# A change to a kernel

A Trainium2 kernel in raw Bass. Each change is traced through the code before it is run; then its result is given, and at the end why.

## The inputs

The reference program's inputs, by name, type and shape:

~~~text
x: float32 [2, 512, 128]
ctx_1024: float32 [2, 32, 128]
mask_BxSxS2_bf0: bool [2, 512, 32]
mask_BxS2_bf0: bool [2, 32]
mask_Bx1xSxS2_if1: int32 [2, 1, 512, 32]
L0_attn_qkv_w: float32 [384, 128]
L0_attn_qkv_b: float32 [384]
L0_attn_proj_w: float32 [128, 128]
L0_attn_proj_b: float32 [128]
L0_xattn_Wq: float32 [128, 128]
L0_xattn_bq: float32 [128]
L0_xattn_Wk: float32 [128, 128]
L0_xattn_bk: float32 [128]
L0_xattn_Wv: float32 [128, 128]
L0_xattn_bv: float32 [128]
L0_xattn_Wo: float32 [128, 128]
L0_xattn_bo: float32 [128]
L0_ffn_w1: float32 [512, 128]
L0_ffn_b1: float32 [512]
L0_ffn_w2: float32 [128, 512]
L0_ffn_b2: float32 [128]
L1_attn_Wq: float32 [128, 128]
L1_attn_Wk: float32 [128, 128]
L1_attn_Wv: float32 [128, 128]
L1_attn_Wo: float32 [128, 128]
L1_attn_bo: float32 [128]
L1_xattn_Wv: float32 [128, 128]
L1_xattn_Wk: float32 [128, 128]
L1_xattn_Wq: float32 [128, 128]
L1_xattn_Wo: float32 [128, 128]
L1_xattn_bo: float32 [128]
L1_ffn_W1: float32 [512, 128]
L1_ffn_b1: float32 [512]
L1_ffn_W2: float32 [128, 512]
L1_ffn_b2: float32 [128]
~~~

## The kernel

This version passes the check below. Parts that the changes do not touch are left out, as marked.

~~~python
from contextlib import ExitStack
import numpy as np
import concourse.bass as bass
from concourse import mybir
from concourse.alu_op_type import AluOpType as ALU
F32 = mybir.dt.float32
BF16 = mybir.dt.bfloat16
U8 = mybir.dt.uint8
I32 = mybir.dt.int32
ACT = mybir.ActivationFunctionType
AX = mybir.AxisListType
RMAX = bass.bass_isa.ReduceOp.max
RADD = bass.bass_isa.ReduceOp.add
B, S, D, H, S2, F = 2, 512, 128, 16, 32, 512
HD = D // H
P = 128
NT = B * S // P
TB = S // P
T = B * S
FC = F // P
# ... lines 21 to 26 stand in the diff
_c = 0
for _n, _w in (("qkv", 384), ("proj", D), ("xq0", D), ("xk0", D), ("xv0", D), ("xo0", D), ("aq", D), ("ak", D),
               ("av", D), ("ao", D), ("xq1", D), ("xk1", D), ("xv1", D), ("xo1", D)):
# ... lines 30 to 77 left out
QUAD = 4
EW = 32
LEAD = 6
def build(nc, x, xT, wT, cols, rows, consts, ctxT, w1, w2, g1, g2, m0, m1, out):
    ctx = ExitStack()
    with ctx:
        def sb(name, shape, dt=F32):
            return ctx.enter_context(nc.sbuf_tensor(name, shape, dt))
        names = {}
        def sem(name):
            if name not in names:
                names[name] = ctx.enter_context(nc.semaphore(name))
            return names[name]
        ps = ctx.enter_context(nc.psum_tensor("ps", [P, 8, 512], F32))
        bounce = nc.dram_tensor("bounce", (2, B, P, 3, S), BF16, kind="Internal").ap()
        def bank(n):
            return ps[:, n, :]
        W = sb("W", [P, W_COLS])
        C = sb("C", [P, C_COLS])
        R = sb("R", [P, R_COLS])
        K = sb("K", [P, K_COLS])
        XTQ = sb("XTQ", [P, 3 * T])
        XT = [XTQ[:, i * T:(i + 1) * T] for i in range(2)]
        QT = XTQ[:, 2 * T:3 * T]
        PE_ = XTQ[:, 0:2 * HEADW].rearrange("p (a n) -> p a n", a=2)
        X = [sb(f"X{i}", [P, NT, D]) for i in range(2)]
        XB = sb("XB", [P, NT, D])
        RES = sb("RES", [P, NT, D])
        rest = RES[:, :, :].rearrange("p (a t) d -> p a (t d)", a=2)
        stats = sb("stats", [P, NT, 6])
        mv = sb("mv", [P, NT, 2])
# ... lines 109 to 114 stand in the diff
        causalB = sb("causalB", [P, P], BF16)
        causalTB = sb("causalTB", [P, P], BF16)
        repB = sb("repB", [S2, H * S2], BF16)
        eps1 = sb("eps1", [P, 1])
        HH = sb("HH", [P, FC * T])
        QKV = HH[:, 0:NT * 3 * D].rearrange("p (t c) -> p t c", t=NT)
# ... lines 121 to 130 left out
        HQ = KUall[0][:, 0:FC * T]
# ... lines 132 to 135 left out
        WN = {n: KUall[1][:, 2 * F * i:2 * F * (i + 1)].bitcast(F32) for i, n in enumerate(WNAMES)}
# ... lines 137 to 187 left out
        srow = sb("srow", [P, D])
        irow = sb("irow", [P, D])
        brow = sb("brow", [P, D])
        tsc = sb("tsc", [P, 4, NT])
        def w(name):
            return W[:, W_AT[name][0]:W_AT[name][1]]
        def row(name):
            return R[:, R_AT[name][0]:R_AT[name][1]]
        def k(name):
# ... lines 197 to 202 stand in the diff
            return a.rearrange("p (a b) -> p a b", b=n)
        block = ctx.enter_context(nc.Block())
        @block.sync
        def _(sp):
            sp.dma_start(XT[0][:, :], xT).then_inc(sem("xT_loaded"), 16)
            sp.dma_start(w("qkv"), wT[:, 0:384]).then_inc(sem("qkv_loaded"), 16)
            sp.dma_start(C[:, :], cols).then_inc(sem("cols_loaded"), 16)
            sp.dma_start(R[:, :], rows.partition_broadcast(P)).then_inc(sem("rows_loaded"), 16)
            sp.dma_start(K[:, :], consts).then_inc(sem("consts_loaded"), 16)
            sp.dma_start(X[0][:, :, :], x.rearrange("b (t p) d -> p (b t) d", p=P)).then_inc(sem("x_loaded"), 16)
            sp.dma_start(W[:, 384:W_COLS], wT[:, 384:W_COLS]).then_inc(sem("w_loaded"), 16)
            sp.dma_start(CT[:, :], ctxT).then_inc(sem("ctx_loaded"), 16)
            sp.dma_start(mwords[:, :], m0).then_inc(sem("m0_loaded"), 16)
            sp.dma_start(mraw1[:, :], m1).then_inc(sem("m1_loaded"), 16)
            for n, a in (("w1n", w1), ("w2n", w2), ("g1n", g1), ("g2n", g2)):
                src = a.rearrange("(j p) d -> p j d", p=P) if a.shape[0] == F else a
                dst = split(WN[n][:, :], D) if a.shape[0] == F else WN[n][:, :]
                sp.dma_start(dst, src).then_inc(sem(n + "_loaded"), 16)
            sp.wait_ge(sem("ks_ones"), 1)
            for b in range(B):
                sl = slice(b * S, (b + 1) * S)
                for n, (name, src, dst) in enumerate((("q", QC, QS), ("k", KC, KS))):
                    sp.wait_ge(sem(f"{name}_split"), b + 1)
                    sp.dma_start(bounce[n, b, :, :, :], src[:, :, sl]).then_inc(sem(f"{name}_out{b}"), 16)
                for n, (name, src, dst) in enumerate((("q", QC, QS), ("k", KC, KS))):
                    sp.wait_ge(sem(f"{name}_out{b}"), 16)
                    stored = bounce[n, b, :, :, :].rearrange("(h r) c n -> c r h n", r=16)
                    for at, count, part_q, part_k in STACKS:
                        for i in range(count):
# ... lines 232 to 240 stand in the diff
            def step(ins):
                chain[0] += 1
                ins.then_inc(sem("pool_step"), 1)
                pool.wait_ge(sem("pool_step"), chain[0])
            nc.gpsimd.memset(half[:, :], -0.5).then_inc(sem("half_set"), 1)
# ... lines 246 to 251 left out
            nc.gpsimd.tensor_copy(identB[:, :], k("ident")).then_inc(sem("identB_ready"), 1)
            nc.gpsimd.tensor_copy(causalB[:, :], k("causal"))
            nc.gpsimd.tensor_copy(causalTB[:, :], k("causalT")).then_inc(sem("causal_ready"), 1)
            nc.gpsimd.tensor_copy(repB[:, :], k("rep")[0:S2, :]).then_inc(sem("rep_ready"), 1)
# ... lines 256 to 262 stand in the diff
            last.then_inc(sem("ctxrep_ready"), 1)
# ... lines 264 to 266 left out
            for b in range(B):
                sl = slice(b * S, (b + 1) * S)
                step(nc.gpsimd.tensor_scalar(mf[:, sl], mraw0[:, sl], padf[:, b:b + 1], NEG, ALU.add, ALU.mult))
            step(nc.gpsimd.tensor_copy(MB[:, 0, :], mf[:, :]))
            step(nc.gpsimd.tensor_scalar(mf[:, :], mraw1[:, :], 0.0, -1e20, ALU.is_equal, ALU.mult))
            nc.gpsimd.tensor_copy(MB[:, 1, :], mf[:, :]).then_inc(sem("masks_ready"), 1)
# ... lines 273 to 285 stand in the diff
            for n in range(2):
# ... lines 287 to 295 left out
            for l in range(2, 6):
# ... lines 297 to 314 stand in the diff
                    if t >= 2:
# ... lines 316 to 325 stand in the diff
                nc.scalar.activation(xk[:, n, :], ps[:, 7, n * 64:n * 64 + 64], ACT.Identity,
                                     bias=C[:, 3:4] if n == 0 else 0.0).then_inc(sem("xk_ready"), 1)
            for b in range(B):
                act.wait_ge(sem("fq_psum"), b + 1)
                nc.scalar.activation(QT[:, b * S:(b + 1) * S], bank(2 * b), ACT.Sigmoid, bias=C[:, 0:1],
# ... lines 331 to 333 left out
            for b in range(B):
                act.wait_ge(sem("qkv_biased"), TB * (b + 1))
                sl = QKV[:, b * TB:(b + 1) * TB, 0:2 * D]
                nc.scalar.activation(sl, sl, ACT.Sigmoid).then_inc(sem("fqk_tok"), 1)
            act.wait_ge(sem("eps_set"), 1)
            for b in range(B):
                act.wait_ge(sem("con_psum"), b + 1)
                nc.scalar.activation(fa[:, b, :], ps[:, b, 0:TB * H], ACT.Sigmoid,
# ... lines 342 to 361 stand in the diff
                for n, (name, C3) in enumerate((("q", QC), ("k", KC))):
                    act.wait_ge(sem(f"{name}_rest"), b + 1)
                    nc.scalar.copy(C3[:, 1, sl], rest[:, n, :]).then_inc(sem(f"{name}_middle"), 1)
            for n in range(LEAD - 1, NH + LEAD + 1):
# ... lines 366 to 374 left out
                if 0 <= c < NH:
# ... lines 376 to 378 left out
                    nc.scalar.activation(PE_[:, c % 2, :], ps[:, 3:6, :].rearrange("p a b -> p (a b)")[:, 0:HEADW],
                                         ACT.Exp, scale=SCALE).then_inc(sem("aexp_ready"), 1)
                if c >= QUAD and c % QUAD == 0:
                    g = c // QUAD - 1
                    act.wait_ge(sem("pv_done"), c)
# ... lines 384 to 406 stand in the diff
            def step(ins):
                chain[0] += 1
# ... lines 409 to 432 stand in the diff
                    if t < NT:
                        dve.wait_ge(sem("xs_psum"), NT * n + t + 1)
                        s3 = split(bank(t % 2), S2)
                        step(nc.vector.tensor_reduce(xmax[:, t, :], s3, AX.X, ALU.max))
                        if t >= 2:
                            dve.wait_ge(sem("xp_ready"), NT * n + t - 1)
                        nc.vector.tensor_tensor(SS[:, t % 2, :, :], s3, xmax[:, t, :].unsqueeze(2).to_broadcast([P, H, S2]),
                                                ALU.subtract).then_inc(sem("xs_shifted"), 1)
                    if t >= 3:
# ... lines 442 to 448 left out
                        nc.vector.tensor_tensor(split(ATT[:, u, :], HD), split(o[:, 0:D], HD), heads(xz[:, u % 2, :]),
                                                ALU.mult).then_inc(sem("att_ready"), 1)
            def quantise_int8(n, by_chunk, at):
                dve.wait_ge(sem(n + "_loaded"), 16)
                if by_chunk:
                    step(nc.vector.tensor_reduce(wam[:, at:at + FC], split(WN[n][:, :], D), AX.X, ALU.max,
                                                 apply_absolute_value=True))
# ... lines 456 to 461 left out
                for j in range(c):
                    sl = slice(j * F // c, (j + 1) * F // c)
                    step(nc.vector.tensor_scalar(wtmp[:, sl], WN[n][:, sl], winv[:, at + j:at + j + 1], ROUND, ALU.mult, ALU.add))
                nc.vector.tensor_scalar(WQ[n][:, :], wtmp[:, :], ROUND, None, ALU.subtract).then_inc(sem(n + "_quantised"), 1)
# ... lines 466 to 485 left out
            for t in range(NT):
                dve.wait_ge(sem("qkv_psum"), t + 1)
                nc.vector.tensor_tensor(QKV[:, t, :], ps[:, 4 + t % 4, 0:3 * D], row("qkv_b"), ALU.add).then_inc(sem("qkv_biased"), 1)
            for b in range(B):
                dve.wait_ge(sem("fqk_ready"), b + 1)
                sl = slice(b * S, (b + 1) * S)
# ... lines 492 to 495 left out
                nc.vector.scalar_tensor_tensor(wden[:, b, :, :], k("head16").unsqueeze(1).to_broadcast([P, 2, H]), 1e-6,
                                               wden[:, b, :, :], ALU.mult, ALU.add).then_inc(sem("wden_ready"), 1)
# ... lines 498 to 521 left out
            for b in range(B):
                dve.wait_ge(sem("kv_psum"), b + 1)
                nc.vector.tensor_tensor(kvm[:, b, :], ps[:, 4 + b, 0:D], k("headblk"), ALU.mult).then_inc(sem("kvm_ready"), 1)
                step(nc.vector.reciprocal(zr[:, b, :], ps[:, 4 + b, D:D + H]))
                dve.wait_ge(sem("alloc_ready"), b + 1)
                step(nc.vector.scalar_tensor_tensor(fa[:, b, :], fa[:, b, :], float(S), den[:, b, 0, :], ALU.mult, ALU.mult))
                step(nc.vector.tensor_tensor(split(fa[:, b, :], H), split(fa[:, b, :], H),
                                             zr[:, b, :].unsqueeze(1).to_broadcast([P, TB, H]), ALU.mult))
            for b in range(B):
# ... lines 531 to 539 stand in the diff
                dve.wait_ge(sem(g + "_loaded"), 16)
                nc.vector.tensor_reduce(gsum[:, n:n + 1], WN[g][:, :], AX.X, ALU.add, apply_absolute_value=True
                                        ).then_inc(sem("gabs_ready"), 1)
            for n, g in enumerate(("g1n", "g2n")):
                dve.wait_ge(sem("gall_ready"), n + 1)
                step(nc.vector.tensor_scalar(ws[:, 5 + n:6 + n], gall[:, n:n + 1], 1.0 / (F * D), 1e-5, ALU.mult, ALU.max))
                step(nc.vector.reciprocal(winv[:, 5 + n:6 + n], ws[:, 5 + n:6 + n]))
                step(nc.vector.tensor_scalar(wtmp[:, :], WN[g][:, :], winv[:, 5 + n:6 + n], 1.0, ALU.mult, ALU.min))
                step(nc.vector.tensor_scalar(wtmp[:, :], wtmp[:, :], -1.0, ROUND, ALU.max, ALU.add))
                step(nc.vector.tensor_scalar(WQ[g][:, :], wtmp[:, :], ROUND, None, ALU.subtract))
                nc.vector.tensor_copy(WQ[g][:, 0:2], WQ[g][:, 0:2]).then_inc(sem(g + "_quantised"), 1)
# ... lines 551 to 557 stand in the diff
            step(nc.vector.tensor_scalar(fs[:, 4:5], fall[:, 0:1], 1e-8, 1.0 / 255.0, ALU.max, ALU.mult))
            step(nc.vector.reciprocal(fs[:, 5:6], fs[:, 4:5]))
            dve.wait_ge(sem("xT_ready"), B * 1 + 2)
            step(nc.vector.tensor_scalar(xqf[:, :], XT[0][:, :], fs[:, 5:6], 0.0, ALU.mult, ALU.max))
            nc.vector.tensor_scalar(XQT[:, :], xqf[:, :], ROUND, ROUND, ALU.add, ALU.subtract).then_inc(sem("xint_ready"), 1)
# ... lines 563 to 577 left out
            for j in range(FC):
                sl = slice(j * T, (j + 1) * T)
                step(nc.vector.tensor_scalar(HH[:, sl], HH[:, sl], fs[:, 7:8], ROUND, ALU.mult, ALU.add))
                nc.vector.tensor_scalar(HQ[:, sl], HH[:, sl], ROUND, 255.0, ALU.subtract, ALU.min).then_inc(sem("hq_ready"), 1)
            dve.wait_ge(sem("srow_psum"), 1)
            step(nc.vector.tensor_scalar(srow[:, :], ps[:, 4, 0:D], fs[:, 6:7], None, ALU.mult))
            step(nc.vector.reciprocal(irow[:, :], srow[:, :]))
            step(nc.vector.tensor_tensor(brow[:, :], row("res2"), irow[:, :], ALU.mult))
# ... lines 586 to 595 stand in the diff
                for n, (name, C3) in enumerate((("q", QC), ("k", KC))):
# ... lines 597 to 602 stand in the diff
                    dve.wait_ge(sem(f"{name}_middle"), b + 1)
                    dve.wait_ge(sem(f"{name}_rest"), b + 1)
                    nc.vector.tensor_tensor(C3[:, 2, sl], rest[:, n, :], C3[:, 1, sl], ALU.subtract
                                            ).then_inc(sem(f"{name}_split"), 1)
            for b in range(B):
                dve.wait_ge(sem("av_psum"), b + 1)
                nc.vector.tensor_copy(VA[:, b * TB:(b + 1) * TB, :, 0:HD].rearrange("p t h d -> p (t h) d"),
                                      split(bank(6 + b), HD)).then_inc(sem("va_ready"), 1)
            def mask_keys(b):
                sl = slice(b * S, (b + 1) * S)
# ... lines 613 to 627 left out
            def split_maxima(g):
                dve.wait_ge(sem("max_ready"), QUAD * (g + 1))
# ... lines 630 to 635 left out
                nc.vector.tensor_tensor(low, nrest[:, :, :], middle, ALU.subtract).then_inc(sem("ns_ready"), 1)
            def normalise(g):
# ... lines 638 to 644 left out
                last.then_inc(sem("quad_ready"), 1)
            dve.wait_ge(sem("ns_cleared"), 1)
            mask_keys(0)
            for n in range(NH + LEAD + 3):
                if n < NH:
                    head_maxima(n)
                    if n % QUAD == QUAD - 1:
                        split_maxima(n // QUAD)
                    if n == 1:
# ... lines 654 to 666 stand in the diff
            step(nc.vector.tensor_scalar(tsc[:, 0, :], tsc[:, 0, :], ws[:, 5:6], None, ALU.mult))
            for t in range(NT):
# ... lines 669 to 726 stand in the diff
                            pe.wait_ge(sem("xs_shifted"), NT * n + t - 1)
# ... lines 728 to 733 stand in the diff
                        if u >= 2:
                            pe.wait_ge(sem("xpT_ready"), NT * n + u - 1)
# ... lines 736 to 741 stand in the diff
                        if u >= 2:
                            pe.wait_ge(sem("att_ready"), NT * TILED[l] + u - 1)
                        for j in range(4):
# ... lines 745 to 750 stand in the diff
                mm(ps[:, 7, n * 64:n * 64 + 64], w(f"xk{n}"), CT[:, :], start=True, stop=True).then_inc(sem("xk_psum"), 1)
            pe.wait_ge(sem("ctxrep_ready"), 1)
            for n in range(2):
                for b in range(B):
                    mm(ps[:, 6, tile(2 * n + b)], CR[:, b, :, :].rearrange("p a k -> p (a k)"), w(f"xv{n}"),
# ... lines 756 to 764 left out
            for t in range(NT):
                if t >= 4:
                    pe.wait_ge(sem("qkv_biased"), t - 3)
                mm(ps[:, 4 + t % 4, 0:3 * D], XT[0][:, tile(t)], w("qkv"), start=True, stop=True).then_inc(sem("qkv_psum"), 1)
# ... lines 769 to 793 left out
            for b in range(B):
# ... lines 795 to 798 left out
                for i in range(TB):
                    last = mm(ps[:, 4 + b, D:D + H], ones[:, :], comp[:, b, tile(i, H)], start=(i == 0), stop=(i == TB - 1))
                last.then_inc(sem("kv_psum"), 1)
            pe.wait_ge(sem("alloc_ready"), 2)
            for b in range(B):
                pe.wait_ge(sem("kvm_ready"), b + 1)
# ... lines 805 to 817 stand in the diff
                for j in range(FC):
# ... lines 819 to 822 left out
            for n in range(FC * B):
# ... lines 824 to 826 left out
                mm(bank(n % 4), WQT["w1n"][:, tile(j)], XQT[:, b * S:(b + 1) * S], start=True, stop=True).then_inc(sem("fh_psum"), 1)
            mm(ps[:, 4, 0:D], ws[:, FC:FC + 1].to_broadcast([P, P]), k("ident"), start=True, stop=True).then_inc(sem("srow_psum"), 1)
            pe.wait_ge(sem("hq_ready"), FC)
            for b in range(B):
                for i in range(TB):
                    t = b * TB + i
                    for j in range(FC):
# ... lines 834 to 841 stand in the diff
                for i in range(TB):
                    last = mm(bank(6 + b)[:, tile(i)], XT[1][:, tile(b * TB + i)], w("av"), start=True, stop=True)
                last.then_inc(sem("av_psum"), 1)
            pe.wait_ge(sem("q_rest"), B)
            pe.wait_ge(sem("k_rest"), B)
# ... lines 847 to 863 left out
            def transpose_maxima(g):
                b, h = g * QUAD // H, g * QUAD % H
                pe.wait_ge(sem("ns_ready"), g + 1)
                if g >= 2:
                    pe.wait_ge(sem("quad_ready"), g - 1)
# ... lines 869 to 874 left out
            def second_pass(c):
# ... lines 876 to 878 left out
                if c % QUAD == 0:
                    pe.wait_ge(sem("negmT_ready"), c // QUAD + 1)
# ... lines 881 to 902 left out
                    last = nc.tensor.transpose(bank(6 + g % 2)[:, tile(t)], OT[:, tile(t)], k("ident"))
                last.then_inc(sem("oT_psum"), 1)
            for n in range(NH + LEAD + 3):
# ... lines 906 to 915 left out
                if 0 <= c - 1 < NH:
# ... lines 917 to 938 stand in the diff
                    for j in range(FC):
# ... lines 940 to 947 stand in the diff
                                  start=(j == 0), stop=(j == FC - 1))
                    last.then_inc(sem("gy_psum"), 1)
def kernel(**inputs):
# ... lines 951 to 953 left out
    order = ("L0_attn_qkv_w", "L0_attn_proj_w", "L0_xattn_Wq", "L0_xattn_Wk", "L0_xattn_Wv", "L0_xattn_Wo",
# ... lines 955 to 983 left out
~~~

## The check

Each version is built for the chip and then run in the instruction-level simulator with its race detector on. The run must end, and the outputs must be finite and agree with the reference within bounds. A version can fail by a data race, a semaphore race, a deadlock, NaN or inf, wrong values, a read of memory that it has not written, or a refusal by the build. The simulator fills memory that was never written with NaN and refuses most reads of bytes that still belong to an earlier tile.

## Change 1, to the kernel above

~~~diff
--- before.py
+++ after.py
@@ -21,6 +21,8 @@
 SCALE = 1.0 / float(np.sqrt(HD))
 ATTN = {0: 0, 1: 1, 3: 2, 4: 3}
 TILED = {0: 0, 1: 1, 4: 2}
+OUT_W = {0: "proj", 1: "xo0", 3: "ao", 4: "xo1"}
+LAG = 4
 ROUND = 1.5 * 2.0 ** 23
 NEG = -1e30
 W_AT = {}
@@ -109,6 +111,8 @@
         rstd = sb("rstd", [P, NT])
         half = sb("half", [P, NT])
         varp = sb("varp", [P, NT])
+        nmean = sb("nmean", [P, NT])
+        nbias = sb("nbias", [P, NT])
         ATT = sb("ATT", [P, NT, D])
         ATTT = sb("ATTT", [P, T])
         identB = sb("identB", [P, P], BF16)
@@ -197,6 +201,8 @@
             return K[:, K_AT[name][0]:K_AT[name][1]]
         def tile(t, n=P):
             return slice(t * n, (t + 1) * n)
+        def batch(b):
+            return slice(b * TB, (b + 1) * TB)
         def heads(a):
             return a.unsqueeze(2).to_broadcast([P, a.shape[1], HD])
         def split(a, n):
@@ -232,9 +238,11 @@
                             part = part_q + i if n == 0 else part_k
                             sp.dma_start(dst[16 * (at + i):16 * (at + i) + 16, :, sl], stored[part, :, :, :]
                                          ).then_inc(sem(f"{name}_stacked{b}"), 16)
-            sp.wait_ge(sem("ln_applied"), NT * 5 + NT)
-            sp.dma_start(out.rearrange("b (t p) d -> p (b t) d", p=P), X[0][:, :, :]).then_inc(sem("stored"), 16)
-            sp.wait_ge(sem("stored"), 16)
+            for b in range(B):
+                sp.wait_ge(sem(f"ln_applied{b}"), 6)
+                sp.dma_start(out[b].rearrange("(t p) d -> p t d", p=P), X[0][:, b * TB:(b + 1) * TB, :]
+                             ).then_inc(sem("stored"), 16)
+            sp.wait_ge(sem("stored"), 16 * B)
         @block.gpsimd
         def _(pool):
             chain = [0]
@@ -256,7 +264,7 @@
             pool.wait_ge(sem("rows_loaded"), 16)
             pool.wait_ge(sem("x_loaded"), 16)
             nc.gpsimd.tensor_tensor(XB[:, :, :], X[0][:, :, :], row("res0").unsqueeze(1).to_broadcast([P, NT, D]),
-                                    ALU.add).then_inc(sem("xb_ready"), 1)
+                                    ALU.add).then_inc(sem("xb_ready"), B)
             pool.wait_ge(sem("ctx_loaded"), 16)
             for b in range(B):
                 last = nc.gpsimd.tensor_copy(CR[:, b, :, :], CT[:, tile(b, S2)].unsqueeze(1).to_broadcast([P, 4, S2]))
@@ -273,13 +281,18 @@
             def ln_pool(l):
                 for b in range(B):
                     pool.wait_ge(sem("ln_var"), B * l + b + 1)
-                    sl = slice(b * TB, (b + 1) * TB)
-                    nc.gpsimd.tensor_tensor(rstd[:, sl], varp[:, sl], half[:, sl], ALU.pow).then_inc(sem("ln_rstd"), 1)
+                    sl = batch(b)
+                    power = nc.gpsimd.tensor_tensor(rstd[:, sl], varp[:, sl], half[:, sl], ALU.pow)
+                    if b == 0:
+                        step(power)
+                        power = nc.gpsimd.tensor_tensor(nbias[:, sl], nmean[:, sl], rstd[:, sl], ALU.mult)
+                    power.then_inc(sem("ln_rstd"), 1)
                 if l in (0, 2, 3, 4):
-                    pool.wait_ge(sem("ln_applied"), NT * l + NT)
-                    nc.gpsimd.tensor_tensor(XB[:, :, :], X[(l + 1) % 2][:, :, :],
-                                            row(f"res{l + 1}").unsqueeze(1).to_broadcast([P, NT, D]),
-                                            ALU.add).then_inc(sem("xb_ready"), 1)
+                    for b in range(B):
+                        pool.wait_ge(sem(f"ln_applied{b}"), l + 1)
+                        nc.gpsimd.tensor_tensor(XB[:, batch(b), :], X[(l + 1) % 2][:, batch(b), :],
+                                                row(f"res{l + 1}").unsqueeze(1).to_broadcast([P, TB, D]),
+                                                ALU.add).then_inc(sem("xb_ready"), 1)
             pool.wait_ge(sem("half_set"), 1)
             ln_pool(0)
             ln_pool(1)
@@ -297,18 +310,23 @@
                 ln_pool(l)
         @block.scalar
         def _(act):
-            def xt_copy(l):
-                for b in range(B):
-                    act.wait_ge(sem("xT_psum"), B * (l - 1) + b + 1)
-                    nc.scalar.copy(XT[l % 2][:, b * S:(b + 1) * S], bank(4 + b)).then_inc(sem("xT_ready"), 1)
-            def att_copy(l):
-                for b in range(B):
-                    act.wait_ge(sem("attT_psum"), B * ATTN[l] + b + 1)
-                    nc.scalar.copy(ATTT[:, b * S:(b + 1) * S], bank(4 + b)).then_inc(sem("attT_ready"), 1)
+            def ln_apply(l):
+                act.wait_ge(sem("ln_rstd"), B * l + 1)
+                for t in range(TB):
+                    last = nc.scalar.activation(X[(l + 1) % 2][:, t, :], RES[:, t, :], ACT.Identity,
+                                                bias=nbias[:, t:t + 1], scale=rstd[:, t:t + 1])
+                last.then_inc(sem("ln_applied0"), 1)
+            def xt_copy(l, b):
+                act.wait_ge(sem("xT_psum"), B * (l - 1) + b + 1)
+                nc.scalar.copy(XT[l % 2][:, b * S:(b + 1) * S], bank(4 + b)).then_inc(sem("xT_ready"), 1)
+            def att_copy(l, b):
+                act.wait_ge(sem("attT_psum"), B * ATTN[l] + b + 1)
+                nc.scalar.copy(ATTT[:, b * S:(b + 1) * S], bank(4 + b)).then_inc(sem("attT_ready"), 1)
             def cross(l, n):
                 for b in range(B):
+                    xt_copy(l, b)
                     act.wait_ge(sem("xq_psum"), B * n + b + 1)
-                    nc.scalar.activation(QT[:, b * S:(b + 1) * S], bank(b), ACT.Identity,
+                    nc.scalar.activation(QT[:, b * S:(b + 1) * S], bank(4 + b), ACT.Identity,
                                          bias=C[:, 2:3] if n == 0 else 0.0).then_inc(sem("xq_ready"), 1)
                 for t in range(NT):
                     act.wait_ge(sem("xs_shifted"), NT * n + t + 1)
@@ -316,10 +334,14 @@
                         act.wait_ge(sem("xp_transposed"), NT * n + t - 1)
                     nc.scalar.activation(PP[:, t % 2, :], SS[:, t % 2, :, :].rearrange("p h k -> p (h k)"), ACT.Exp,
                                          scale=SCALE).then_inc(sem("xp_ready"), 1)
+                    if t == NT - 1:
+                        att_copy(l, 0)
                     act.wait_ge(sem("xp_transposed"), NT * n + t + 1)
                     if t >= 2:
                         act.wait_ge(sem("xo_psum"), NT * n + t - 1)
                     nc.scalar.copy(PT[:, t % 2, :], bank(2 + t % 2)).then_inc(sem("xpT_ready"), 1)
+                att_copy(l, 1)
+                ln_apply(l)
             act.wait_ge(sem("cols_loaded"), 16)
             for n in range(2):
                 act.wait_ge(sem("xk_psum"), 2)
@@ -342,20 +364,22 @@
                                      bias=eps1[:, 0:1]).then_inc(sem("alloc_ready"), 1)
                 act.wait_ge(sem("con_clipped"), b + 1)
                 nc.scalar.activation(comp[:, b, :], alloc_in[:, b, :], ACT.Exp).then_inc(sem("comp_ready"), 1)
-            att_copy(0)
-            xt_copy(1)
+            att_copy(0, 0)
+            att_copy(0, 1)
+            ln_apply(0)
             cross(1, 0)
-            att_copy(1)
-            xt_copy(2)
+            xt_copy(2, 0)
+            xt_copy(2, 1)
             act.wait_ge(sem("f1_scales"), 1)
             for n in range(FC * B):
                 j, b = n // B, n % B
                 act.wait_ge(sem("fh_psum"), n + 1)
                 nc.scalar.activation(HH[:, j * T + b * S:j * T + (b + 1) * S], bank(n % 4), ACT.Relu,
                                      bias=bq1[:, j:j + 1], scale=sc1[:, j:j + 1]).then_inc(sem("fh_ready"), 1)
-            xt_copy(3)
+            ln_apply(2)
             for b in range(B):
                 sl = slice(b * S, (b + 1) * S)
+                xt_copy(3, b)
                 for n, (name, C3) in enumerate((("q", QC), ("k", KC))):
                     act.wait_ge(sem(f"a{name}_psum"), b + 1)
                     nc.scalar.copy(C3[:, 0, sl], bank(2 * n + b)).then_inc(sem(f"{name}_high"), 1)
@@ -384,23 +408,24 @@
                     if g >= 1:
                         act.wait_ge(sem("oT_psum"), g)
                     nc.scalar.copy(OT[:, :], bank(6 + g % 2)).then_inc(sem("o_ready"), 1)
-            att_copy(3)
-            xt_copy(4)
+            att_copy(3, 0)
+            att_copy(3, 1)
+            ln_apply(3)
             cross(4, 1)
-            att_copy(4)
             act.wait_ge(sem("gxT_psum"), 1)
             nc.scalar.copy(XQT[:, :], bank(4).bitcast(BF16)).then_inc(sem("gxT_ready"), 1)
-            for t in range(NT + 1):
+            for t in range(NT + LAG):
                 if t < NT:
                     act.wait_ge(sem("gh_biased"), t + 1)
                     sl = HH[:, t * F:(t + 1) * F]
                     nc.scalar.activation(sl, sl, ACT.Gelu).then_inc(sem("gh_ready"), 1)
-                if t >= 1:
-                    u = t - 1
+                if t >= LAG:
+                    u = t - LAG
                     act.wait_ge(sem("ghT_psum"), u + 1)
                     if u >= 2:
                         act.wait_ge(sem("gy_psum"), u - 1)
                     nc.scalar.copy(HQT[:, u % 2, :], bank(4 + u % 2).bitcast(BF16)[:, 0:F]).then_inc(sem("ghT_ready"), 1)
+            ln_apply(5)
         @block.vector
         def _(dve):
             chain = [0]
@@ -409,24 +434,28 @@
                 ins.then_inc(sem("dve_step"), 1)
                 dve.wait_ge(sem("dve_step"), chain[0])
             def layer_norm(l, residual):
-                dst = X[(l + 1) % 2]
                 for b in range(B):
+                    residual(b)
                     for t in range(b * TB, (b + 1) * TB):
-                        residual(t)
-                        step(nc.vector.bn_stats(stats[:, t, :], RES[:, t, :]))
-                        step(nc.vector.bn_aggr(mv[:, t, :], stats[:, t, :]))
-                    sl = slice(b * TB, (b + 1) * TB)
+                        last = nc.vector.bn_stats(stats[:, t, :], RES[:, t, :])
+                    step(last)
+                    for t in range(b * TB, (b + 1) * TB):
+                        last = nc.vector.bn_aggr(mv[:, t, :], stats[:, t, :])
+                    step(last)
+                    sl = batch(b)
+                    if b == 0:
+                        nc.vector.tensor_scalar(nmean[:, sl], mv[:, sl, 0], -1.0, None, ALU.mult)
                     nc.vector.tensor_scalar(varp[:, sl], mv[:, sl, 1], 1e-5, None, ALU.add).then_inc(sem("ln_var"), 1)
-                for b in range(B):
-                    dve.wait_ge(sem("ln_rstd"), B * l + b + 1)
-                    for t in range(b * TB, (b + 1) * TB):
-                        nc.vector.tensor_scalar(dst[:, t, :], RES[:, t, :], mv[:, t, 0:1], rstd[:, t:t + 1],
-                                                ALU.subtract, ALU.mult).then_inc(sem("ln_applied"), 1)
-            def attn_residual(l, xb):
-                def residual(t):
-                    dve.wait_ge(sem("y_psum"), B * l + t // TB + 1)
-                    dve.wait_ge(sem("xb_ready"), xb)
-                    step(nc.vector.tensor_tensor(RES[:, t, :], ps[:, 6 + t // TB, tile(t % TB)], XB[:, t, :], ALU.add))
+                dve.wait_ge(sem("ln_rstd"), B * l + 2)
+                for t in range(TB, NT):
+                    last = nc.vector.tensor_scalar(X[(l + 1) % 2][:, t, :], RES[:, t, :], mv[:, t, 0:1], rstd[:, t:t + 1],
+                                                   ALU.subtract, ALU.mult)
+                last.then_inc(sem("ln_applied1"), 1)
+            def attn_residual(l, order):
+                def residual(b):
+                    dve.wait_ge(sem("y_psum"), B * l + b + 1)
+                    dve.wait_ge(sem("xb_ready"), B * order + b + 1)
+                    step(nc.vector.tensor_tensor(RES[:, batch(b), :], split(bank(4 + b), D), XB[:, batch(b), :], ALU.add))
                 return residual
             def cross(l, n):
                 for t in range(NT + 3):
@@ -531,9 +560,9 @@
                 dve.wait_ge(sem("fo_psum"), b + 1)
                 nc.vector.tensor_tensor(ATT[:, b * TB:(b + 1) * TB, :].rearrange("p t (h d) -> p (t h) d", d=HD),
                                         split(bank(b), HD), heads(fa[:, b, :]), ALU.mult).then_inc(sem("att_ready"), TB)
-            layer_norm(0, attn_residual(0, 1))
+            layer_norm(0, attn_residual(0, 0))
             cross(1, 0)
-            layer_norm(1, attn_residual(1, 2))
+            layer_norm(1, attn_residual(1, 1))
             quantise_int8("w1n", True, 0)
             quantise_int8("w2n", False, FC)
             for n, g in enumerate(("g1n", "g2n")):
@@ -551,7 +580,8 @@
             for n, g in enumerate(("w1n", "w2n", "g1n", "g2n")):
                 dve.wait_ge(sem("wT_psum"), n + 1)
                 nc.vector.tensor_copy(WQT[g][:, :], bank(n).bitcast(BF16)[:, 0:F]).then_inc(sem("wT_ready"), 1)
-            dve.wait_ge(sem("ln_applied"), NT * 1 + NT)
+            dve.wait_ge(sem("ln_applied0"), 2)
+            dve.wait_ge(sem("ln_applied1"), 2)
             step(nc.vector.tensor_reduce(fs[:, 0:1], X[0][:, :, :], AX.XY, ALU.max))
             nc.vector.tensor_copy(fs[:, 2:3], fs[:, 0:1]).then_inc(sem("xmax_ready"), 1)
             dve.wait_ge(sem("xall_ready"), 1)
@@ -586,10 +616,11 @@
             step(nc.vector.tensor_scalar(brow[:, :], brow[:, :], ROUND, ROUND, ALU.add, ALU.subtract))
             step(nc.vector.tensor_tensor(brow[:, :], brow[:, :], srow[:, :], ALU.mult))
             step(nc.vector.tensor_tensor(XB[:, :, :], X[0][:, :, :], brow[:, :].unsqueeze(1).to_broadcast([P, NT, D]), ALU.add))
-            def ffn_residual(t):
-                dve.wait_ge(sem("y_psum"), B * 2 + t // TB + 1)
-                step(nc.vector.tensor_tensor(RES[:, t, :], ps[:, 6 + t // TB, tile(t % TB)], srow[:, :], ALU.mult))
-                step(nc.vector.tensor_tensor(RES[:, t, :], RES[:, t, :], XB[:, t, :], ALU.add))
+            def ffn_residual(b):
+                dve.wait_ge(sem("y_psum"), B * 2 + b + 1)
+                step(nc.vector.tensor_tensor(RES[:, batch(b), :], split(bank(6 + b), D),
+                                             srow[:, :].unsqueeze(1).to_broadcast([P, TB, D]), ALU.mult))
+                step(nc.vector.tensor_tensor(RES[:, batch(b), :], RES[:, batch(b), :], XB[:, batch(b), :], ALU.add))
             layer_norm(2, ffn_residual)
             for b in range(B):
                 sl = slice(b * S, (b + 1) * S)
@@ -597,6 +628,8 @@
                     dve.wait_ge(sem(f"{name}_high"), b + 1)
                     if b:
                         dve.wait_ge(sem(f"{name}_split"), b)
+                    else:
+                        dve.wait_ge(sem("ln_applied1"), 3)
                     nc.vector.tensor_tensor(rest[:, n, :], bank(2 * n + b), C3[:, 0, sl], ALU.subtract
                                             ).then_inc(sem(f"{name}_rest"), 1)
                 for n, (name, C3) in enumerate((("q", QC), ("k", KC))):
@@ -654,13 +687,11 @@
                         mask_keys(1)
                 if n >= LEAD + 2 and (n - LEAD - 2) % QUAD == QUAD - 1:
                     normalise((n - LEAD - 2) // QUAD)
-            layer_norm(3, attn_residual(3, 3))
+            layer_norm(3, attn_residual(3, 2))
             cross(4, 1)
-            layer_norm(4, attn_residual(4, 4))
-            def token_scales(amax, a, ws_at):
-                n = amax.shape[1]
-                return n
-            dve.wait_ge(sem("ln_applied"), NT * 4 + NT)
+            layer_norm(4, attn_residual(4, 3))
+            dve.wait_ge(sem("ln_applied0"), 5)
+            dve.wait_ge(sem("ln_applied1"), 5)
             step(nc.vector.tensor_reduce(tsc[:, 0, :], X[1][:, :, :], AX.X, ALU.max, apply_absolute_value=True))
             step(nc.vector.tensor_scalar(tsc[:, 0, :], tsc[:, 0, :], 1e-5, 1.0 / 127.0, ALU.max, ALU.mult))
             step(nc.vector.reciprocal(tsc[:, 1, :], tsc[:, 0, :]))
@@ -669,58 +700,69 @@
                 last = nc.vector.tensor_scalar(xqf[:, tile(t)], X[1][:, t, :], tsc[:, 1, t:t + 1], ROUND, ALU.mult, ALU.add)
             step(last)
             nc.vector.tensor_scalar(XQ[:, :], xqf[:, :], ROUND, 127.0, ALU.subtract, ALU.min).then_inc(sem("gx_ready"), 1)
-            for t in range(NT + 1):
-                if t < NT:
-                    dve.wait_ge(sem("gh_psum"), t + 1)
-                    nc.vector.scalar_tensor_tensor(HH[:, t * F:(t + 1) * F], bank(t % 4), tsc[:, 0, t:t + 1], row("g_b1"),
-                                                   ALU.mult, ALU.add).then_inc(sem("gh_biased"), 1)
-                if t >= 1:
-                    u = t - 1
-                    dve.wait_ge(sem("gh_ready"), u + 1)
-                    hh = HH[:, u * F:(u + 1) * F]
-                    step(nc.vector.tensor_reduce(tsc[:, 2, u:u + 1], hh, AX.X, ALU.max, apply_absolute_value=True))
-                    step(nc.vector.tensor_scalar(tsc[:, 2, u:u + 1], tsc[:, 2, u:u + 1], 1e-5, 1.0 / 127.0, ALU.max, ALU.mult))
-                    step(nc.vector.reciprocal(tsc[:, 3, u:u + 1], tsc[:, 2, u:u + 1]))
-                    step(nc.vector.tensor_scalar(hh, hh, tsc[:, 3, u:u + 1], ROUND, ALU.mult, ALU.add))
-                    nc.vector.tensor_scalar(HQ[:, u * F:(u + 1) * F], hh, ROUND, 127.0, ALU.subtract, ALU.min
-                                            ).then_inc(sem("ghq_ready"), 1)
+            for pair in range(NT // 2 + 1):
+                if pair < NT // 2:
+                    for t in (2 * pair, 2 * pair + 1):
+                        dve.wait_ge(sem("gh_psum"), t + 1)
+                        nc.vector.scalar_tensor_tensor(HH[:, t * F:(t + 1) * F], bank(t % 4), tsc[:, 0, t:t + 1], row("g_b1"),
+                                                       ALU.mult, ALU.add).then_inc(sem("gh_biased"), 1)
+                if pair >= 1:
+                    u = 2 * (pair - 1)
+                    dve.wait_ge(sem("gh_ready"), u + 2)
+                    hh = HH[:, u * F:(u + 2) * F]
+                    step(nc.vector.tensor_reduce(tsc[:, 2, u:u + 2], split(hh, F), AX.X, ALU.max, apply_absolute_value=True))
+                    step(nc.vector.tensor_scalar(tsc[:, 2, u:u + 2], tsc[:, 2, u:u + 2], 1e-5, 1.0 / 127.0, ALU.max, ALU.mult))
+                    step(nc.vector.reciprocal(tsc[:, 3, u:u + 2], tsc[:, 2, u:u + 2]))
+                    for v in (u, u + 1):
+                        last = nc.vector.tensor_scalar(HH[:, v * F:(v + 1) * F], HH[:, v * F:(v + 1) * F], tsc[:, 3, v:v + 1], ROUND,
+                                                       ALU.mult, ALU.add)
+                    step(last)
+                    nc.vector.tensor_scalar(HQ[:, u * F:(u + 2) * F], hh, ROUND, 127.0, ALU.subtract, ALU.min
+                                            ).then_inc(sem("ghq_ready"), 2)
             step(nc.vector.tensor_scalar(tsc[:, 2, :], tsc[:, 2, :], ws[:, 6:7], None, ALU.mult))
-            def ternary_residual(t):
-                dve.wait_ge(sem("gy_psum"), TB * (t // TB + 1))
-                dve.wait_ge(sem("xb_ready"), 5)
-                step(nc.vector.scalar_tensor_tensor(RES[:, t, :], ps[:, 6 + t // TB, tile(t % TB)], tsc[:, 2, t:t + 1],
-                                                    XB[:, t, :], ALU.mult, ALU.add))
+            def ternary_residual(b):
+                dve.wait_ge(sem("gy_psum"), TB * (b + 1))
+                dve.wait_ge(sem("xb_ready"), B * 4 + b + 1)
+                for t in range(b * TB, (b + 1) * TB):
+                    last = nc.vector.scalar_tensor_tensor(RES[:, t, :], ps[:, 6 + b, tile(t % TB)], tsc[:, 2, t:t + 1],
+                                                          XB[:, t, :], ALU.mult, ALU.add)
+                step(last)
             layer_norm(5, ternary_residual)
         @block.tensor
         def _(pe):
             mm = nc.tensor.matmul
             def project(dst, name, src, b):
                 return mm(dst, w(name), src[:, b * S:(b + 1) * S], start=True, stop=True)
-            def attention_tail(l, name):
+            def transpose_att(l, b):
+                if l == 3:
+                    pe.wait_ge(sem("quad_ready"), H // QUAD * (b + 1))
+                else:
+                    pe.wait_ge(sem("att_ready"), NT * TILED[l] + TB * (b + 1))
+                for i in range(TB):
+                    last = nc.tensor.transpose(bank(4 + b)[:, tile(i)], ATT[:, b * TB + i, :], k("ident"))
+                last.then_inc(sem("attT_psum"), 1)
+            def project_out(l, b):
+                pe.wait_ge(sem("attT_ready"), B * ATTN[l] + b + 1)
+                for i in range(TB):
+                    last = mm(bank(4 + b)[:, tile(i)], ATTT[:, tile(b * TB + i)], w(OUT_W[l]), start=True, stop=True)
+                last.then_inc(sem("y_psum"), 1)
+            def attention_tail(l):
                 for b in range(B):
-                    if l == 3:
-                        pe.wait_ge(sem("quad_ready"), H // QUAD * (b + 1))
-                    else:
-                        pe.wait_ge(sem("att_ready"), NT * TILED[l] + TB * (b + 1))
-                    for i in range(TB):
-                        last = nc.tensor.transpose(bank(4 + b)[:, tile(i)], ATT[:, b * TB + i, :], k("ident"))
-                    last.then_inc(sem("attT_psum"), 1)
+                    transpose_att(l, b)
                 for b in range(B):
-                    pe.wait_ge(sem("attT_ready"), B * ATTN[l] + b + 1)
-                    for i in range(TB):
-                        last = mm(bank(6 + b)[:, tile(i)], ATTT[:, tile(b * TB + i)], w(name), start=True, stop=True)
-                    last.then_inc(sem("y_psum"), 1)
-            def transpose_x(l):
-                for b in range(B):
-                    pe.wait_ge(sem("ln_applied"), NT * (l - 1) + TB * (b + 1))
-                    for i in range(TB):
-                        last = nc.tensor.transpose(bank(4 + b)[:, tile(i)], X[l % 2][:, b * TB + i, :], k("ident"))
-                    last.then_inc(sem("xT_psum"), 1)
+                    project_out(l, b)
+            def transpose_x(l, b):
+                pe.wait_ge(sem(f"ln_applied{b}"), l)
+                for i in range(TB):
+                    last = nc.tensor.transpose(bank(4 + b)[:, tile(i)], X[l % 2][:, b * TB + i, :], k("ident"))
+                last.then_inc(sem("xT_psum"), 1)
+            def queries(l, n, b):
+                transpose_x(l, b)
+                pe.wait_ge(sem("xT_ready"), B * (l - 1) + b + 1)
+                project(bank(4 + b), f"xq{n}", XT[l % 2], b).then_inc(sem("xq_psum"), 1)
             def cross(l, n):
-                for b in range(B):
-                    pe.wait_ge(sem("xT_ready"), B * (l - 1) + b + 1)
-                    project(bank(b), f"xq{n}", XT[l % 2], b).then_inc(sem("xq_psum"), 1)
-                pe.wait_ge(sem("xq_ready"), B * n + B)
+                queries(l, n, 0)
+                pe.wait_ge(sem("xq_ready"), B * n + 1)
                 for t in range(NT + 2):
                     if t < NT:
                         if t >= 2:
@@ -728,6 +770,12 @@
                         mm(bank(t % 2), QT[:, tile(t)], KB[:, n, t // TB, :, :].rearrange("p h k -> p (h k)"),
                            start=True, stop=False)
                         mm(bank(t % 2), MB[:, n, tile(t)], repB[:, :], start=False, stop=True).then_inc(sem("xs_psum"), 1)
+                    if t == 0:
+                        queries(l, n, 1)
+                    if t == TB - 1:
+                        pe.wait_ge(sem("xq_ready"), B * n + B)
+                    if t == NT:
+                        transpose_att(l, 0)
                     if 1 <= t <= NT:
                         u = t - 1
                         pe.wait_ge(sem("xp_ready"), NT * n + u + 1)
@@ -736,6 +784,8 @@
                         for j in range(4):
                             last = nc.tensor.transpose(bank(2 + u % 2)[:, tile(j)], PP[:, u % 2, tile(j)], k("ident"))
                         last.then_inc(sem("xp_transposed"), 1)
+                    if t == NT:
+                        project_out(l, 0)
                     if t >= 2:
                         u = t - 2
                         pe.wait_ge(sem("xpT_ready"), NT * n + u + 1)
@@ -745,6 +795,8 @@
                             last = mm(bank(6 + u % 2)[:, 0:D + H], PT[:, u % 2, tile(j)], VB[:, n, u // TB, j, :],
                                       start=(j == 0), stop=(j == 3))
                         last.then_inc(sem("xo_psum"), 1)
+                transpose_att(l, 1)
+                project_out(l, 1)
             pe.wait_ge(sem("w_loaded"), 16)
             pe.wait_ge(sem("ctx_loaded"), 16)
             for n in range(2):
@@ -805,13 +857,12 @@
                 for i in range(TB):
                     last = mm(bank(b)[:, tile(i)], QT[:, tile(b * TB + i)], kvm[:, b, :], start=True, stop=True)
                 last.then_inc(sem("fo_psum"), 1)
-            attention_tail(0, "proj")
-            transpose_x(1)
+            attention_tail(0)
             pe.wait_ge(sem("kb_ready"), 2)
             pe.wait_ge(sem("masks_ready"), 1)
             cross(1, 0)
-            attention_tail(1, "xo0")
-            transpose_x(2)
+            transpose_x(2, 0)
+            transpose_x(2, 1)
             pe.wait_ge(sem("identB_ready"), 1)
             for n, g in enumerate(("w1n", "w2n", "g1n", "g2n")):
                 pe.wait_ge(sem(g + "_quantised"), 1)
@@ -834,8 +885,8 @@
                         last = mm(bank(6 + b)[:, tile(i)], HQ[:, j * T + t * P:j * T + (t + 1) * P], WQT["w2n"][:, tile(j)],
                                   start=(j == 0), stop=(j == FC - 1))
                 last.then_inc(sem("y_psum"), 1)
-            transpose_x(3)
-            for b in range(B):
+            for b in range(B):
+                transpose_x(3, b)
                 pe.wait_ge(sem("xT_ready"), B * 2 + b + 1)
                 project(bank(b), "aq", XT[1], b).then_inc(sem("aq_psum"), 1)
                 project(bank(2 + b), "ak", XT[1], b).then_inc(sem("ak_psum"), 1)
@@ -917,22 +968,20 @@
                     weigh(c - 1)
                 if c >= 2 and (c - 2) % QUAD == QUAD - 1:
                     transpose_outputs((c - 2) // QUAD)
-            attention_tail(3, "ao")
-            transpose_x(4)
+            attention_tail(3)
             cross(4, 1)
-            attention_tail(4, "xo1")
             pe.wait_ge(sem("gx_ready"), 1)
             for t in range(NT):
                 last = nc.tensor.transpose(bank(4).bitcast(BF16)[:, tile(t)], XQ[:, tile(t)], identB[:, :])
             last.then_inc(sem("gxT_psum"), 1)
             pe.wait_ge(sem("gxT_ready"), 1)
-            for t in range(NT + 2):
+            for t in range(NT + LAG + 1):
                 if t < NT:
                     if t >= 4:
                         pe.wait_ge(sem("gh_biased"), t - 3)
                     mm(bank(t % 4), XQT[:, tile(t)], WQT["g1n"][:, :], start=True, stop=True).then_inc(sem("gh_psum"), 1)
-                if 1 <= t <= NT:
-                    u = t - 1
+                if LAG <= t < NT + LAG:
+                    u = t - LAG
                     pe.wait_ge(sem("ghq_ready"), u + 1)
                     if u >= 2:
                         pe.wait_ge(sem("ghT_ready"), u - 1)
@@ -940,8 +989,8 @@
                         last = nc.tensor.transpose(bank(4 + u % 2).bitcast(BF16)[:, tile(j)], HQ[:, u * F + j * P:u * F + (j + 1) * P],
                                                    identB[:, :])
                     last.then_inc(sem("ghT_psum"), 1)
-                if t >= 2:
-                    u = t - 2
+                if t >= LAG + 1:
+                    u = t - LAG - 1
                     pe.wait_ge(sem("ghT_ready"), u + 1)
                     for j in range(FC):
                         last = mm(bank(6 + u // TB)[:, tile(u % TB)], HQT[:, u % 2, tile(j)], WQT["g2n"][:, tile(j)],
~~~

### Trace

1. Hunks in order.
- `OUT_W`, `LAG = 4`; `nmean`, `nbias` ([P, 8], 32 bytes per partition each); `batch(b)`.
- Output stored as two DMAs, gated by `ln_applied0` and `ln_applied1`.
- Pool: first `xb_ready` adds B; batch 0 also gets `nbias`; `XB` is built per batch.
- ACT: `ln_apply` normalises batch 0; `xt_copy` and `att_copy` are per batch; queries leave bank 4+b; the tail sits inside `cross`.
- DVE: batched residual and statistics, batch 1 normalisation, attention y from bank 4+b, `rest` waits `ln_applied1`, paired ternary steps.
- PE: `queries`, early `transpose_att`/`project_out`, lagged ternary loop.

2. Counts of `ln_applied`. ACT runs `ln_apply` for 0, 1 (in cross), 2, 3, 4 (in cross), 5, once each, so `ln_applied0` ends at 6. DVE runs six layer norms, so `ln_applied1` ends at 6. The store waits for 6 on each. `stored` gets 16 twice and is waited only at 32, so no partial count is trusted. `transpose_x(l, b)` waits for l, which is the output of layer l-1. These counts agree.

3. `xb_ready`: the initial add gives 2, then `ln_pool` at l = 0, 2, 3, 4 gives 3-4, 5-6, 7-8, 9-10. Residuals use orders 0, 1, 2, 3 with `B * order + b + 1`, and ternary waits 9 and 10. Layer 2 fills XB on DVE itself. May Pool overwrite XB batch 0 while DVE reads batch 1? Those are disjoint slices, and batch 0 was read before `ln_var`, which precedes `ln_rstd` and `ln_applied0`.

4. Who writes `nmean` and `nbias`? DVE steps the last `bn_aggr`, writes `nmean`, then `varp` with `ln_var`. The Trainium skill describes the Vector queue as strict FIFO, so the later increment follows the earlier instruction. Pool waits on `ln_var`, steps the power, and only then multiplies; that `step` closes the Pool read of `rstd`. ACT waits `B * l + 1`, reached by the `nbias` instruction. DVE waits `B * l + 2` before batch 1. Next-layer overwrites of `rstd` and `nbias` follow `ln_var`, hence y, hence a PE wait on `ln_applied0`, so ACT has finished reading.

5. RES is read by ACT now. Does DVE overwrite it early? In cross layers y for batch 0 comes at PE t = 8, after `queries(l, n, 1)` at t = 0 waited `ln_applied1`, and after `ln_applied0`. Layers 2 and 5 have explicit DVE waits on both. `rest` aliases RES: `q_high` is incremented by ACT after `ln_apply(2)`, covering batch 0, and `ln_applied1 >= 3` covers DVE's own batch 1 reads. The same waits cover `mv`.

6. X overwrites: `ln_apply(l)` writes `X[(l+1)%2]`, holding layer l-2's output. Its readers are the transposes for l-1 and the XB add consumed by residual l-1; both precede. At l = 1 the initial X was read for XB order 0, already consumed. At l = 3 the readers of X[0] in layer 2 are DVE's, before its layer norm 2.

7. Cross, l = 1, first trips. PE transposes X batch 0 into bank 4 after DVE has read y there. ACT copies to XT (`xT_ready` 1); PE projects into bank 4; ACT moves it to QT (`xq_ready` 1). PE waits 1 and scores t = 0 in bank 0, then does batch 1 in bank 5 after `ln_applied1`. ACT's b = 1 calls match that order. DVE increments `ln_applied1` before entering cross. At t = 3 PE waits `xq_ready` 2 before t = 4 reads QT batch 1. For n = 1 the values are 3 and 4.

8. Cross, tail. Does the early tail deadlock? PE t = 8 waits `att_ready` base+4; DVE makes u = 3 at its trip 6, needing score 7 and `xo_psum` 4, both issued earlier. ACT at t = 7 raises `xp_ready` 8 and then waits in `att_copy(l, 0)`; PE's `transpose_att(l, 0)` comes ahead of its u = 7 transposes, so it does not need ACT's later copy. ACT copies, PE transposes u = 7 (`xpT_ready` 6 already there), then `project_out` waits for that copy and writes bank 4. u = 6 uses `xpT_ready` 7, raised at ACT t = 6. At t = 9 ACT's t = 7 copy frees u = 7; batch 1 follows in bank 5. ACT then reaches `ln_apply`, needing only DVE and Pool. No cycle is found.

9. PSUM conflicts: banks 0-1 scores, 2-3 transposes, 6-7 xo, 4-5 tail. Bank 4 alternates PE, ACT, PE, ACT, PE, ACT, PE, DVE with `xT_psum`, `xT_ready`, `xq_psum`, the xq handoff, `attT_psum`, `attT_ready`, `y_psum`. Layer 3's per-batch loop writes av into bank 6+b; FFN y there was read before `ln_applied{b}` 3. Bank 1 for scores at t = 1 and banks 2-3, 6-7 are written after `ln_applied1`, so no earlier DVE reader remains.

10. Ternary loop. PE t = 0..3 gives `gh_psum` 4 with no ghq wait. DVE pair 1 reaches `gh_ready` 2 and raises `ghq_ready` 2. PE t = 4: `gh_biased` 1, u = 0 transpose. t = 5: u = 1, then gy u = 0 needs `ghT_ready` 1 from ACT t = 4, which needs `gh_biased` 5 from score 5, issued. t = 6: `ghq_ready` 3 needs pair 2, satisfied by score 6. ACT t = 6 needs `gy_psum` 1, issued at PE t = 5. t = 10: `ghq_ready` 7 needs pair 4 and `gh_ready` 8 from ACT t = 7. The end trips 11 and 12 give u = 7 both times. Paired shapes [P, 2, 512] reduce to [P, 2], and the multiplies are stepped before HQ.

11. Operand legality: Identity takes [P, 1] bias and scale, as the Trainium skill allows for ACTIVATE. The batched DVE residuals have one PSUM input, [P, 4, 128], and an SBUF input. The Pool additions touch SBUF only. The left-out lines 287-295 could hold an old `ln_applied` wait; nothing printed shows one.

12. The riskiest new access is ACT's reading RES, `rstd` and `nbias` while DVE proceeds; it closes with `pe.wait_ge(sem(f"ln_applied{b}"), l)` ahead of the next y or, in layers 2 and 5, DVE's explicit waits, and DVE's own batch 1 reads close with the added `ln_applied1` wait for `rest`. The early tail in cross was the likeliest hang and its order matches on both engines. The forecast is a pass, with residual risk in unseen lines.

Verdict before the run: it passes the check (chance of passing: 87 in 100).

### Result

The version passed the check.

## Why change 1 passed

A near version failed with a data race:

~~~text
RaceCondition: Single-core race (core 0)
WRITE(RES) without proper synchronization with prior op READ(RES) which is DVE instruction #264, but this WRITE is only synchronized with DVE instructions through #263.
Prior Instruction I-1078 : DVE TensorScalarPtr wait:S[ln_rstd]>=6 out=[dt.float32@X1_set+512:[[1024, 128], [1, 128]]] in=[dt.float32@RES_set+512:[[1024, 128], [1, 128]], dt.float32@mv_set+8:[[16, 128], [1, 1]], dt.float32@rstd_set+4:[[8, 128], [1, 1]]] op0=AluOpType.subtract reverse0=False op1=AluOpType.mult reverse1=False apply_transpose=False is_tensor_scalar_addr=False is_scalar_tensor_tensor=False is_tensor_tensor_scan=False negate_second_output=False 
[cut]
~~~

From that version to this one (the hunks that bear on the fault; 2 others are left out):

~~~diff
--- before.py
+++ after.py
@@ -23,4 +23,5 @@
 TILED = {0: 0, 1: 1, 4: 2}
 OUT_W = {0: "proj", 1: "xo0", 3: "ao", 4: "xo1"}
+LAG = 4
 ROUND = 1.5 * 2.0 ** 23
 NEG = -1e30
@@ -628,4 +629,6 @@
                     if b:
                         dve.wait_ge(sem(f"{name}_split"), b)
+                    else:
+                        dve.wait_ge(sem("ln_applied1"), 3)
                     nc.vector.tensor_tensor(rest[:, n, :], bank(2 * n + b), C3[:, 0, sl], ALU.subtract
                                             ).then_inc(sem(f"{name}_rest"), 1)
@@ -973,11 +976,11 @@
             last.then_inc(sem("gxT_psum"), 1)
             pe.wait_ge(sem("gxT_ready"), 1)
-            for t in range(NT + 2):
+            for t in range(NT + LAG + 1):
                 if t < NT:
                     if t >= 4:
                         pe.wait_ge(sem("gh_biased"), t - 3)
                     mm(bank(t % 4), XQT[:, tile(t)], WQT["g1n"][:, :], start=True, stop=True).then_inc(sem("gh_psum"), 1)
-                if 1 <= t <= NT:
-                    u = t - 1
+                if LAG <= t < NT + LAG:
+                    u = t - LAG
                     pe.wait_ge(sem("ghq_ready"), u + 1)
                     if u >= 2:
~~~

The easiest place to break is the `rest` write, because `rest` is a view of `RES`: `rest[:, 0, :]` covers tiles 0–3 and `rest[:, 1, :]` tiles 4–7. For b = 0, `q_high` and `k_high` follow PE projections that need only `transpose_x(3, 0)`, hence `ln_applied0`. `transpose_x(3, 1)`, which waits for `ln_applied1`, comes in the next trip. So DVE's batch 1 reads need `dve.wait_ge(sem("ln_applied1"), 3)`, reached when the last layer 2 normalisation completes.

The near version lacked that wait. Its message names a DVE read with `ln_rstd` >= 6 (layer 2) at `RES_set+512`, `mv_set+8` and `rstd_set+4`, which is tile 4. The writer is cut off; likely it is the k write, n = 1, b = 0. The rule comes from the message: a DVE write must be synchronized, by a wait or an explicit drain, with an earlier DVE read of the same bytes. Whether the chip would corrupt data is not run.

`LAG = 4` carries weight too. With `u = t - 1`, PE at t = 1 waits `ghq_ready` 1, while DVE's pair 1 first needs `gh_psum` 4 and only 2 are issued: a deadlock behind the race, not run. With the lag, PE issues five scores (t = 0 to 4) before that wait.

The trace in hindsight. The forecast was right. Step 5 decided it, with "`ln_applied1 >= 3` covers DVE's own batch 1 reads", and step 12 named that wait again. Step 10 closes the LAG risk with correct counts: "`gh_psum` 4 with no ghq wait", then `ghq_ready` 2 before u = 0.

Step 6 is false in "the readers of X[0] in layer 2 are DVE's": PE also reads it in `transpose_x(2, 0)` and `transpose_x(2, 1)`. Its conclusion stands, since those transposes complete before layer 2's output. Step 4's "hence a PE wait on `ln_applied0`" does not hold for layer 5: PE has no wait for `ln_applied0` 5 there, and the order comes from DVE's own wait for `ln_applied0` 5 ahead of `gx_ready`, so the conclusion stands.

Step 11 left open an old `ln_applied` wait in the left-out lines 287-295; the run ended, so none blocks it. The pass also settles step 8's doubt about a hang in the cross tail, in the simulator only.

To carry over. When a layer norm is split by batch across two engines and its source buffer is reused under another view, check that each half's overwrite waits for that half's own reader, same-engine reads included. When a consumer starts working in pairs, recount how far the producer must run ahead.
